# A change to a kernel

A Trainium2 kernel in raw Bass. Each change is traced through the code before it is run; then its result is given, and at the end why.

## The inputs

The reference program's inputs, by name, type and shape:

~~~text
L0_attn_x: float32 [8, 256, 128]
L0_attn_Wq: float32 [128, 128]
L0_attn_Wk: float32 [128, 128]
L0_attn_Wv: float32 [128, 128]
L0_ffn_Wg: float32 [128, 8]
L0_ffn_W1: float32 [8, 128, 512]
L0_ffn_b1: float32 [8, 512]
L0_ffn_W2: float32 [8, 512, 128]
L0_ffn_b2: float32 [8, 128]
L0_c: float32 [8, 128]
L0_wmod: float32 [128, 768]
L1_attn_W_qkv: float32 [384, 128]
L1_attn_b_qkv: float32 [384]
L1_attn_W_out: float32 [128, 128]
L1_attn_b_out: float32 [128]
L1_ffn_Wr: float32 [128, 8]
L1_ffn_br: float32 [8]
L1_ffn_W1: float32 [8, 128, 512]
L1_ffn_b1: float32 [8, 512]
L1_ffn_W2: float32 [8, 512, 128]
L1_ffn_b2: float32 [8, 128]
L1_c: float32 [8, 128]
L1_wmod: float32 [128, 768]
~~~

## The kernel

This version passes the check below. Parts that the changes do not touch are left out, as marked.

~~~python
import math
from contextlib import ExitStack
import concourse.bass as bass
from concourse import mybir
ALU = mybir.AluOpType
ACT = mybir.ActivationFunctionType
AX_X = mybir.AxisListType.X
F32 = mybir.dt.float32
BF16 = mybir.dt.bfloat16
I32 = mybir.dt.int32
P = 128
B = 8
T = 256
D = 128
N = B * T
NT = N // P
TB = T // P
E = 8
FF = 512
FC = FF // P
HEADS = 16
HD = D // HEADS
HP = HEADS // 2
BL = 64
NB = T // BL
VW = 2 * HD + 1
TOPK = 2
CAP = (N * 2 // E, math.ceil(1.2 * N / E))
NJ = [-(-c // P) for c in CAP]
ROWS = N + 4 * P
ROUNDS = 15
TRY = 3
ATT_SCALE = float(D) ** -0.5
LOC_SCALE = float(HD) ** -0.5
# ... lines 35 to 37 left out
def adaln_moe_kernel(nc, a, out):
    with ExitStack() as ctx:
        def sb(name, shape, dt=F32):
            return ctx.enter_context(nc.sbuf_tensor(name, shape, dt))
        def sem(name):
            return ctx.enter_context(nc.semaphore(name))
        bank = [ctx.enter_context(nc.psum_tensor(f"bank{i}", [P, 512], F32)) for i in range(8)]
        h_dram = [nc.dram_tensor(f"h_rows{l}", [ROWS, D], F32).ap() for l in range(2)]
        y_dram = [nc.dram_tensor(f"y_rows{l}", [ROWS, D], F32).ap() for l in range(2)]
        mod_dram = [nc.dram_tensor(f"mod_rows{l}", [B, 4 * D], F32).ap() for l in range(2)]
        ident = sb("ident", [P, P])
        ones = sb("ones", [P, P])
        ones_b = sb("ones_b", [P, P], BF16)
        upper = sb("upper", [P, P], BF16)
        same = sb("same", [P, P], BF16)
        before = sb("before", [P, P], BF16)
        causal = sb("causal", [P, 3 * P])
        iota_t = sb("iota_t", [P, P, NT], BF16)
        hi_no = sb("hi_no", [P, 4])
        spare = sb("spare", [P, 4])
        nspare = sb("nspare", [P, 4])
        minus_half = sb("minus_half", [P, TB])
        head_mask = sb("head_mask", [P, HEADS])
# ... lines 61 to 78 left out
        b2 = [sb("b2", [P, E, D])] * 2
# ... lines 80 to 86 left out
        x = sb("x", [P, NT, D])
        stats = sb("stats", [P, TB, 6])
        mean_var = sb("mean_var", [P, 4, NT, 2])
        var_eps = sb("var_eps", [P, 4, NT])
        rstd = sb("rstd", [P, 4, NT])
        z = sb("z", [P, 2, TB, D])
        hT = sb("hT", [D, 2, 2 * T])
        qk = sb("qk", [D, 2, 2, T])
# ... lines 95 to 97 left out
        row_max = sb("row_max", [P, 2, HP])
        neg_max = sb("neg_max", [P, 2, TB])
        row_sum = sb("row_sum", [P, 2, TB])
        inv_sum = sb("inv_sum", [P, 2, HP])
# ... lines 102 to 105 left out
        arena = sb("arena", [P, 2 * NB * HP * 2 * BL])
        q_mask = arena[:, :].rearrange("p (a n h k q) -> p a n h k q", a=2, n=NB, h=HP, k=2)
        hid = arena[:, 0:4096].rearrange("p (a c t) -> p a c t", a=2, c=FC)
        onehot = arena[:, 4096:6144].bitcast(BF16).rearrange("p (a t i) -> p a t i", a=2, i=NT)
        xg = arena[:, 6144:6144 + LOOK * 512].rearrange("p (a j d) -> p a j d", a=LOOK, j=4)
        v_grp = sb("v_grp", [P, 2, NB, 2, HP // 2, VW])
        o_blk = sb("o_blk", [P, 2, D // 2])
        oT = sb("oT", [D // 2, 2, 2, T])
        lg = sb("lg", [P, NT, E])
        ex = sb("ex", [P, NT, E])
# ... lines 116 to 121 stand in the diff
        junk = sb("junk", [P, TRY, P], BF16)
        cand = sb("cand", [P, TRY], I32)
        cand_x = sb("cand_x", [P, TRY], I32)
        step_i = sb("step_i", [P, ROUNDS + 1, TRY], I32)
        step_f = sb("step_f", [P, ROUNDS + 1, TRY])
# ... lines 127 to 139 left out
        hi = sb("hi", [P, E, NT])
        lo = sb("lo", [P, E, NT], BF16)
        aux = sb("aux", [P, P, 5], BF16)
# ... lines 143 to 148 left out
        gate_s = sb("gate_s", [P, E, 4])
        gate_t = sb("gate_t", [P, 2, 4])
        xgT = sb("xgT", [D, 2, 4 * P])
        o_e = sb("o_e", [P, 2, 4, D])
        y = sb("y", [P, NT, D])
# ... lines 154 to 162 left out
        s_b2_in = [sem(f"s_b2_in{i}") for i in range(2)]
# ... lines 164 to 166 left out
        s_zero_y = sem("s_zero_y")
        s_mod_out = sem("s_mod_out")
        s_h2_out = [sem(f"s_h2_out{i}") for i in range(2)]
        s_scat = sem("s_scat")
        s_x_out = sem("s_x_out")
# ... lines 172 to 177 stand in the diff
        s_ec_ready = sem("s_ec_ready")
        s_silu_ready = sem("s_silu_ready")
        s_modT_done = sem("s_modT_done")
        s_modT_ready = sem("s_modT_ready")
        s_modr_done = sem("s_modr_done")
# ... lines 183 to 202 left out
        s_sm_ready = sem("s_sm_ready")
        s_p_ready = sem("s_p_ready")
        s_tp_done = sem("s_tp_done")
        s_pt_ready = sem("s_pt_ready")
        s_pv_done = sem("s_pv_done")
# ... lines 208 to 213 stand in the diff
        s_lm_ready = sem("s_lm_ready")
        s_lp_ready = sem("s_lp_ready")
        s_lt_done = sem("s_lt_done")
        s_lt_ready = sem("s_lt_ready")
        s_lpv_done = sem("s_lpv_done")
# ... lines 219 to 224 left out
        s_ex_in = sem("s_ex_in")
# ... lines 226 to 232 left out
        s_thr_ready = sem("s_thr_ready")
# ... lines 234 to 238 left out
        s_slot_free = sem("s_slot_free")
        s_idx_ready = sem("s_idx_ready")
        s_tg_done = sem("s_tg_done")
        s_xgT_ready = sem("s_xgT_ready")
        s_f1_done = sem("s_f1_done")
# ... lines 244 to 249 stand in the diff
        def chain(eng, done):
            n = [0]
            def link(ins):
                n[0] += 1
                ins.then_inc(done, 1)
                eng.wait_ge(done, n[0])
            return link
        def batch_tiles(t, b):
# ... lines 258 to 263 stand in the diff
        @block.sync
        def _(sp):
            for l, (c, w) in enumerate((("L0_c", "L0_wmod"), ("L1_c", "L1_wmod"))):
                sp.dma_start(vec_rows[CC[l]:CC[l] + B, :], a[c]).then_inc(s_vec_in, 16)
            for l, n in enumerate(("L0_ffn_b1", "L1_ffn_b1")):
# ... lines 269 to 285 left out
            for l in range(2):
                for t, r0 in [(h_dram[l], N)] + [(y_dram[l], r0) for r0 in range(0, ROWS, 4 * P)]:
                    sp.dma_start(t[r0:r0 + 4 * P, :].rearrange("(a p) d -> p a d", p=P), zeros[:]
                                 ).then_inc(s_zero_y, 16)
            def mod_rows(l):
                sp.wait_ge(s_modr_ready, l + 1)
                sp.dma_start(mod_dram[l], mod_row[:, l, :, :].rearrange("b k d -> b (k d)")
                             ).then_inc(s_mod_out, 16)
                sp.wait_ge(s_mod_out, 16 * (l + 1))
                sp.dma_start(mod_b[l][:].rearrange("p b k d -> p (b k d)"),
                             mod_dram[l].rearrange("(o b) k -> o (b k)", o=1).partition_broadcast(P)
                             ).then_inc(s_mod_in[l], 16)
            mod_rows(0)
            sp.dma_start(w1[0][:], a["L0_ffn_W1"].rearrange("e d f -> d e f")).then_inc(s_w1_in[0], 16)
            sp.dma_start(w2[0][:], a["L0_ffn_W2"].rearrange("e (c p) d -> p e c d", p=P)).then_inc(s_w2_in[0], 16)
            sp.dma_start(b2[0][:], a["L0_ffn_b2"].rearrange("(o e) d -> o (e d)", o=1).partition_broadcast(P)
                         ).then_inc(s_b2_in[0], 16)
# ... lines 303 to 306 left out
            for l in range(2):
                hv = h_dram[l][0:N, :].rearrange("(i p) d -> p i d", p=P)
# ... lines 309 to 311 left out
                if l == 0:
                    mod_rows(1)
                yv = y_dram[l][0:N, :].rearrange("(i p) d -> p i d", p=P)
                sp.wait_ge(s_scat, 16 * scat_count(l, E))
                for b in range(B):
                    sp.dma_start(batch_tiles(y, b), batch_tiles(yv, b)).then_inc(s_y_in[b], 16)
                if l == 0:
# ... lines 319 to 321 left out
                    sp.dma_start(b2[1][:], a["L1_ffn_b2"].rearrange("(o e) d -> o (e d)", o=1)
                                 .partition_broadcast(P)).then_inc(s_b2_in[1], 16)
# ... lines 324 to 329 left out
        def _(pool):
# ... lines 331 to 338 left out
            g.affine_select(out=ident[:], in_=ident[:], compare_op=ALU.not_equal, fill=1.0, base=0,
                            pattern=[[-1, P]], channel_multiplier=1).then_inc(s_ident_set, 1)
            link(g.memset(minus_half[:], -0.5))
            g.memset(zeros[:].rearrange("p a d -> p (a d)"), 0.0).then_inc(s_zero_set, 1)
            g.memset(ones[:], 1.0)
            link(g.memset(ones_b[:], 1.0))
            link(g.memset(causal[:], 0.0))
            for c in (0, 2):
                last = g.affine_select(out=causal[:, c * P:(c + 1) * P], in_=causal[:, c * P:(c + 1) * P],
# ... lines 348 to 378 stand in the diff
                        g.memset(step_f[:, r, k:k + 1], float((TRY - k) * 4 ** (ROUNDS - 1 - r)))
                g.memset(step_f[:, ROUNDS, :], 0.0).then_inc(s_step_set, 1)
            def gate_parts(l):
                pool.wait_ge(s_val_ready, l + 1)
                if l == 1:
                    pool.wait_ge(s_slot_done, E)
                v2 = val[:].rearrange("p e i -> p (e i)")
                link(g.tensor_copy(aux[:, :, 2], v2))
                link(g.tensor_tensor(gate_r[:, 0, :], v2, aux[:, :, 2], ALU.subtract))
                link(g.tensor_copy(aux[:, :, 3], gate_r[:, 0, :]))
                link(g.tensor_tensor(gate_r[:, 1, :], gate_r[:, 0, :], aux[:, :, 3], ALU.subtract))
                g.tensor_copy(aux[:, :, 4], gate_r[:, 1, :]).then_inc(s_gate_ready, 1)
            def h2_(l, b):
# ... lines 392 to 399 left out
                cb = mod_b[l][:, b:b + 1, CB, :].to_broadcast([P, TB, D])
                sh = mod_b[l][:, b:b + 1, SB_, :].to_broadcast([P, TB, D])
                link(g.tensor_tensor(z2[:, b % 2], z2[:, b % 2], cb, ALU.mult))
                g.tensor_tensor(hb, z2[:, b % 2], sh, ALU.add).then_inc(s_h2_ready, 1)
            def qm_(b):
# ... lines 405 to 411 stand in the diff
                                           head_mask[:, h:h + 1], 1.0, ALU.mult, ALU.mult)
                last.then_inc(s_qm_ready, 1)
            def gather(l, e):
                if e == 0:
                    pool.wait_ge(s_h2_out[0], 16 * B // 2 * (l + 1))
                    pool.wait_ge(s_h2_out[1], 16 * B // 2 * (l + 1))
                    pool.wait_ge(s_zero_y, 16 * 2 * (1 + ROWS // (4 * P)))
                pool.wait_ge(s_idx_ready, E * l + e + 1)
                if E * l + e >= LOOK:
                    pool.wait_ge(s_tg_done, E * l + e + 1 - LOOK)
                for j in range(NJ[l]):
                    m = slot_rows(l, j)
                    g.indirect_dma_start(out=xg[0:m, e % LOOK, j, :], out_offset=None, in_=h_dram[l],
# ... lines 425 to 435 stand in the diff
                                         ).then_inc(s_scat, 16)
# ... lines 437 to 442 stand in the diff
                    pow_(B + st - 4)
# ... lines 444 to 449 stand in the diff
                if 0 <= st < E:
                    gather(0, st)
            for st in range(B + 6):
                if 0 <= st - 5 < B:
# ... lines 454 to 456 left out
                if 0 <= st - 1 < B:
                    qm_(st - 1)
# ... lines 459 to 467 left out
        def _(act):
# ... lines 469 to 473 left out
            def hT_(u):
# ... lines 475 to 481 left out
                else:
                    dst = hT[:, b % 2, :].rearrange("p (n k q) -> p n k q", n=NB, k=2)
                    src = bank[0][:, 0:T].rearrange("p (n q) -> p n q", n=NB).unsqueeze(2).to_broadcast([P, NB, 2, BL])
# ... lines 485 to 492 left out
            def qk_(b):
# ... lines 494 to 496 left out
                g.copy(qk[:, b % 2].rearrange("p k t -> p (k t)"), bank[2 + b % 2][:, :]).then_inc(s_qk_ready, 1)
# ... lines 498 to 514 left out
            def experts(l, fn):
                for e in range(-1, E):
                    u = E * l + e + 1
                    if e + 1 < E:
# ... lines 519 to 523 left out
                        if u >= 2:
                            act.wait_ge(s_f2_done, u - 1)
                        for c in range(FC):
                            act.wait_ge(s_f1_done, FC * u + c + 1)
                            k = B1C[l] + FC * (e + 1) + c
                            g.activation(hid[:, (e + 1) % 2, c, 0:w], bank[c % 2][:, 0:w], fn,
# ... lines 530 to 544 left out
            g.activation(ex[:], lg[:], ACT.Exp, scale=-1.0).then_inc(s_ex_ready, 1)
# ... lines 546 to 552 left out
            def vg_(b):
                act.wait_ge(s_lv_done, b + 1)
                if b >= 2:
                    act.wait_ge(s_lpv_done, NB * (b - 1))
                for k in range(2):
                    r = slice(BL * k, BL * k + BL)
                    src = bank[1][r, :].rearrange("p (g c) -> p g c", c=2 * HD)[:, :, HD * k:HD * k + HD]
                    dst = v_grp[r, b % 2].rearrange("p n h j c -> p (n h j) c")[:, :, HD * k:HD * k + HD]
# ... lines 561 to 571 left out
            def lo_(b):
                act.wait_ge(s_lo_done, NB * (b + 1))
                if b >= 2:
                    act.wait_ge(s_pr_done, b - 1)
                g.copy(oT[:, b % 2].rearrange("p h (n q) -> p n h q", n=NB),
                       bank[6][0:D // 2, :].rearrange("p (n h q) -> p n h q", n=NB, h=2)).then_inc(s_lo_ready, 1)
            for st in range(B + 8):
                for k in range(NB):
                    n = NB * st + k - 10
# ... lines 581 to 584 left out
                    if 0 <= n - 1 < NB * B:
# ... lines 586 to 590 left out
                    if 0 <= n < NB * B:
                        lexp_(n)
            act.wait_ge(s_ex_in, 1)
            g.activation(ex[:], lg[:], ACT.Exp).then_inc(s_ex_ready, 1)
            experts(1, ACT.Silu)
        @block.tensor
        def _(pe):
# ... lines 598 to 609 left out
            def mod_cols(l):
                pe.wait_ge(s_silu_ready, 1)
                pe.wait_ge(s_wmod_in[l], 16)
                if l == 1:
                    pe.wait_ge(s_pt_ready, B)
                for k in range(2):
                    ins = g.matmul(bank[5][:, k * B:(k + 1) * B], wmod[l][:, k * D:(k + 1) * D],
                                   silu_c[:, l, :], start=True, stop=True)
                ins.then_inc(s_modT_done, 1)
            def mod_rows(l):
                if l == 1:
                    pe.wait_ge(s_att_free, B)
                g.matmul(bank[6][0:B, :], silu_c[:, l, :], wmod[l][:, 2 * D:6 * D], start=True, stop=True
                         ).then_inc(s_modr_done, 1)
            mod_cols(0)
# ... lines 625 to 648 left out
            def scores(b):
# ... lines 650 to 652 left out
                for t in range(TB):
                    ins = g.matmul(bank[4][:, t * P:(2 * t + 1) * P], qk[:, b % 2, 0, t * P:(t + 1) * P],
                                   qk[:, b % 2, 1, 0:(t + 1) * P], start=True, stop=True)
# ... lines 656 to 679 left out
            def logits(l, b):
                u = B * l + b
                pe.wait_ge(s_gate_in, 48)
                pe.wait_ge(s_h2T_ready, u + 1)
                for t in range(TB):
                    ins = g.matmul(bank[7][:, t * E:(t + 1) * E], h2T[:, u % 2, t * P:(t + 1) * P], w_gate[l][:],
                                   start=True, stop=True)
# ... lines 687 to 692 stand in the diff
                    g.matmul(bank[2][:, 0:TRY], same[:], count[:], start=True, stop=True).then_inc(s_total_done, 1)
                pe.wait_ge(s_thr_ready, l + 1)
                transposes(bank[3], [thr_b[:]]).then_inc(s_thrT_done, 1)
                pe.wait_ge(s_mask_ready, l + 1)
                pb = bank[0]
                for k, m in enumerate((above, equal)):
                    c = pb[:, k * P:(k + 1) * P]
                    g.matmul(c, upper[:], m[:], start=True, stop=False)
                    g.matmul(c, cnt_b[:, k, :], before[:], start=False, stop=True)
                g.matmul(pb[:, 2 * P:3 * P], cnt_b[:, 0, :], same[:], start=True, stop=True
# ... lines 703 to 705 left out
            def slots(l, e):
                u = E * l + e
                pe.wait_ge(s_hot_ready, u + 1)
                if u >= 2:
                    pe.wait_ge(s_slot_free, u - 1)
                for i in range(NT):
                    ins = g.matmul(bank[4 + e % 2][:, 0:24], onehot[:, e % 2, :, i],
                                   slot_rhs[:, e * NT + i].rearrange("p q j -> p (q j)"),
                                   start=(i == 0), stop=(i == NT - 1))
                ins.then_inc(s_slot_done, 1)
            def tg(l, e):
                u = E * l + e
                r = e % LOOK
                before_ = sum(NJ[ll] for ll in range(l + 1) for ee in range(E)
# ... lines 720 to 723 left out
                transposes(bank[6], [xg[0:slot_rows(l, j), r, j, :] for j in range(NJ[l])]).then_inc(s_tg_done, 1)
# ... lines 725 to 733 left out
            def f2(l, e):
                u = E * l + e
                pe.wait_ge(s_w2_in[l], 16)
                if u >= 2:
                    pe.wait_ge(s_o_ready, u - 1)
# ... lines 739 to 747 stand in the diff
                    if 0 <= st < E:
                        slots(l, st)
                    if 0 <= st - 2 < E:
                        tg(l, st - 2)
                    if 0 <= st - 3 < E:
# ... lines 753 to 755 left out
            for st in range(B + 5):
# ... lines 757 to 760 left out
                if 0 <= st - 3 < B:
                    pv(st - 3)
                if 0 <= st - 5 < B:
                    logits(0, st - 5)
                if 0 <= st - 1 < B:
# ... lines 766 to 772 stand in the diff
                if st - 3 == B - 1:
                    mod_cols(1)
                    mod_rows(1)
            def turn_weights():
                pe.wait_ge(s_wqkv_in, 32)
# ... lines 778 to 786 left out
            def k_(b):
# ... lines 788 to 790 left out
                for i in range(2):
                    ins = g.matmul(bank[1][:, i * T:(i + 1) * T], w_qkvT[:, i, :],
                                   hT[:, b % 2, :].rearrange("p (n k q) -> p n k q", n=NB, k=2)[:, :, 0, :],
                                   start=True, stop=True)
                ins.then_inc(s_qkv_done, 1)
            def v_(b):
                pe.wait_ge(s_lqk_ready, b + 1)
                for n in range(NB):
                    h = hT[:, b % 2, n * 2 * BL:(n + 1) * 2 * BL]
                    ins = g.matmul(bank[1][:, n * D:(n + 1) * D], h, w_qkvT[:, 2, :], start=True, stop=True)
                ins.then_inc(s_lv_done, 1)
# ... lines 802 to 807 stand in the diff
                    ins = g.matmul(bank[2 + n % 2][:, hp * BL:(hp + 1) * BL],
                                   q_mask[:, b % 2, k, hp].rearrange("p h q -> p (h q)"),
                                   qk[:, b % 2, 1, k * BL:(k + 1) * BL], start=True, stop=True)
                ins.then_inc(s_ls_done, 1)
            def lt(n):
# ... lines 813 to 816 left out
            def lpv(n):
                b, k = n // NB, n % NB
# ... lines 819 to 822 left out
                for j in range(HP // 2):
                    ins = g.matmul(bank[5][:, j * 2 * VW:(j + 1) * 2 * VW], probT[:, n % 2, j * P:(j + 1) * P],
                                   v_grp[:, b % 2, k, :, j, :], start=True, stop=True)
                ins.then_inc(s_lpv_done, 1)
            def lo(n):
                b, k = n // NB, n % NB
# ... lines 829 to 843 left out
            for st in range(B + 8):
                for k in range(NB):
                    n = NB * st + k - 9
# ... lines 847 to 850 left out
                    if 0 <= n - 3 < NB * B:
                        lpv(n - 3)
                    if 0 <= n - 2 < NB * B:
# ... lines 854 to 856 left out
                    if 0 <= n - 4 < NB * B:
# ... lines 858 to 862 left out
                    if 0 <= n < NB * B:
# ... lines 864 to 869 left out
        def _(dve):
# ... lines 871 to 875 left out
            link(g.tensor_scalar(silu_t[:], silu_t[:], 1.0, None, ALU.add))
            link(g.reciprocal(silu_t[:], silu_t[:]))
            g.tensor_tensor(silu_c[:], silu_t[:], vec_cols[:, CC[0]:CC[0] + 2 * B].rearrange("p (l b) -> p l b", l=2),
                            ALU.mult).then_inc(s_silu_ready, 1)
            def layer_stats(u):
# ... lines 881 to 889 left out
                g.tensor_scalar(var_eps[:, n, TB * b:TB * b + TB], mean_var[:, n, TB * b:TB * b + TB, 1], EPS, None,
                                ALU.add).then_inc(s_mv_ready[n], 1)
            def normalise(u, dst):
                n, b = u // B, u % B
                dve.wait_ge(s_rstd_ready[n], b + 1)
                for t in range(TB):
                    i = TB * b + t
                    ins = g.tensor_scalar(dst[:, b % 2, t, :], x[:, i, :], mean_var[:, n, i, 0:1],
                                          rstd[:, n, i:i + 1], ALU.subtract, ALU.mult)
# ... lines 899 to 907 left out
            def mod_cols(l):
                dve.wait_ge(s_modT_done, l + 1)
                g.tensor_copy(shift_scale[:, l, 0, :], bank[5][:, 0:B])
                g.tensor_scalar(shift_scale[:, l, 1, :], bank[5][:, B:2 * B], 1.0, None, ALU.add
                                ).then_inc(s_modT_ready, 1)
            def mod_rows(l):
                dve.wait_ge(s_modr_done, l + 1)
                r = mod_row[:, l]
                link(g.tensor_copy(r.rearrange("b k d -> b (k d)"), bank[6][0:B, :]))
                gates = r[:, 0:4:3, :]
                g.tensor_scalar(r[:, CB, :], r[:, CB, :], 1.0, None, ALU.add)
                link(g.tensor_scalar(mod_sgn[:, l], gates, 0.0, 2.0, ALU.is_ge, ALU.mult))
                link(g.tensor_scalar(mod_sgn[:, l], mod_sgn[:, l], -1.0, None, ALU.add))
                link(g.tensor_tensor(gates, gates, mod_sgn[:, l], ALU.mult))
                g.scalar_tensor_tensor(out=gates, in0=gates, scalar=0.25, in1=mod_sgn[:, l],
                                       op0=ALU.max, op1=ALU.mult).then_inc(s_modr_ready, 1)
            def mask_(b):
# ... lines 925 to 928 left out
                for t in range(TB):
                    c = slice(t * P, (2 * t + 1) * P)
                    ins = g.tensor_tensor_reduce(out=prob[:, b % 2, c], in0=bank[4][:, c], in1=causal[:, c], scale=1.0,
                                                 scalar=NEG, op0=ALU.add, op1=ALU.max,
                                                 accum_out=row_max[:, b % 2, t:t + 1])
                link(ins)
                g.tensor_scalar(neg_max[:, b % 2, :], row_max[:, b % 2, 0:TB], -ATT_SCALE, None, ALU.mult
                                ).then_inc(s_sm_ready, 1)
            def x_causal(b):
# ... lines 938 to 940 left out
                for t in range(TB):
                    ins = g.scalar_tensor_tensor(out=att[:, b % 2, t, :], in0=bank[6][:, t * D:(t + 1) * D],
                                                 scalar=inv_sum[:, b % 2, t:t + 1], in1=mod_b[0][:, b, GA, :],
                                                 op0=ALU.mult, op1=ALU.mult)
                ins.then_inc(s_att_free, 1)
                dve.wait_ge(s_att_free, b + 1)
                link(g.tensor_tensor(batch_tiles(x, b), batch_tiles(x, b), att[:, b % 2], ALU.add))
            def lg_(l, b):
                dve.wait_ge(s_lg_done, B * l + b + 1)
                src, dst = bank[7][:, 0:TB * E].rearrange("p (t e) -> p t e", e=E), batch_tiles(lg, b)
                if l == 0:
                    ins = g.tensor_copy(dst, src)
                else:
                    ins = g.tensor_tensor(dst, src, b_gate[:].unsqueeze(1).to_broadcast([P, TB, E]), ALU.add)
                ins.then_inc(s_lg_ready, 1)
            def x_experts(l, b):
                dve.wait_ge(s_y_in[b], 16 * (l + 1))
                gb = mod_b[l][:, b:b + 1, GB, :].to_broadcast([P, TB, D])
                link(g.tensor_tensor(batch_tiles(y, b), batch_tiles(y, b), gb, ALU.mult))
                ins = g.tensor_tensor(batch_tiles(x, b), batch_tiles(x, b), batch_tiles(y, b), ALU.add)
# ... lines 961 to 964 left out
            def values_sigmoid():
                dve.wait_ge(s_ex_ready, 1)
                link(g.tensor_scalar(ex[:], ex[:], 1.0, None, ALU.add))
                link(g.reciprocal(val[:].rearrange("p e i -> p i e"), ex[:]))
            def values_top2():
                def per_token(t):
# ... lines 971 to 978 stand in the diff
                link(g.tensor_tensor(ex[:], ex[:], per_token(tok_r[:]), ALU.mult))
                for i in range(NT):
# ... lines 981 to 995 stand in the diff
                                            in1=ex[:], op0=ALU.add, op1=ALU.add))
            def search(l):
                g.memset(junk[:, 0, 0:1], 0.0).then_inc(s_val_ready, 1)
                dve.wait_ge(s_val_ready, l + 1)
# ... lines 1000 to 1006 left out
                for r in range(ROUNDS):
                    for k in range(TRY):
                        ins = g.tensor_scalar(junk[:, k, :], valT[:], cand[:, k:k + 1].bitcast(F32), None, ALU.is_ge, ALU.add,
# ... lines 1010 to 1014 left out
                    link(g.scalar_tensor_tensor(out=fails[:], in0=bank[2][:, 0:TRY], scalar=float(CAP[l]),
                                                in1=step_f[:, r, TRY - 1:TRY].to_broadcast([P, TRY]),
                                                op0=ALU.is_lt, op1=ALU.mult, accum_out=clear_f[:]))
                    link(g.tensor_copy(clear[:], clear_f[:]))
                    link(g.tensor_tensor(cand[:], cand_x[:], clear[:].to_broadcast([P, TRY]), ALU.bitwise_xor))
                g.tensor_scalar(thr_b[:], ones[:], thr, None, ALU.mult).then_inc(s_thr_ready, 1)
                g.tensor_scalar(junk[:, 0, :], valT[:], thr, None, ALU.is_gt, ALU.add, accum_out=cnt2[:, 0:1])
                link(g.tensor_scalar(junk[:, 1, :], valT[:], thr, None, ALU.is_equal, ALU.add, accum_out=cnt2[:, 1:2]))
                for k in range(2):
                    g.tensor_scalar(cnt_b[:, k, :], ones_b[:], cnt2[:, k:k + 1], None, ALU.mult)
                v2 = val[:].rearrange("p e i -> p (e i)")
                dve.wait_ge(s_thrT_done, l + 1)
                g.tensor_tensor(above[:], v2, bank[3][:, 0:P], ALU.is_gt)
                g.tensor_tensor(equal[:], v2, bank[3][:, 0:P], ALU.is_equal).then_inc(s_mask_ready, 1)
# ... lines 1029 to 1031 left out
                link(g.tensor_scalar(room[:], bank[0][:, 2 * P:3 * P], -1.0, float(CAP[l]), ALU.mult, ALU.add))
                g.tensor_tensor(pos[:], n_equal, room[:], ALU.min)
                link(g.tensor_tensor(fits[:], n_equal, room[:], ALU.is_lt))
                g.tensor_tensor(pos[:], n_above, pos[:], ALU.add)
                link(g.tensor_tensor(chosen[:], equal[:], fits[:], ALU.mult))
                h2d = hi[:].rearrange("p e i -> p (e i)")
                g.tensor_scalar(h2d, pos[:], float(P), None, ALU.is_ge)
                link(g.tensor_tensor(chosen[:], chosen[:], above[:], ALU.add))
                for k in range(2, NJ[l]):
                    link(g.scalar_tensor_tensor(out=h2d, in0=pos[:], scalar=float(k * P), in1=h2d,
                                                op0=ALU.is_ge, op1=ALU.add))
                g.scalar_tensor_tensor(out=lo[:].rearrange("p e i -> p (e i)"), in0=h2d, scalar=-float(P),
                                       in1=pos[:], op0=ALU.mult, op1=ALU.add)
                link(g.scalar_tensor_tensor(out=h2d, in0=chosen[:], scalar=-64.0, in1=h2d, op0=ALU.mult, op1=ALU.add))
            def slot_columns(l, e):
                c = slice(e * NT, (e + 1) * NT)
# ... lines 1048 to 1053 stand in the diff
                                     aux[:, c, :].unsqueeze(3).to_broadcast([P, NT, 5, 4]), ALU.mult))
            def onehots(l, e):
                u = E * l + e
                if u >= 2:
                    dve.wait_ge(s_slot_done, u - 1)
                g.tensor_tensor(onehot[:, e % 2], iota_t[:], lo[:, e, :].unsqueeze(1).to_broadcast([P, P, NT]),
                                ALU.is_equal).then_inc(s_hot_ready, 1)
            def slot_info(l, e):
# ... lines 1062 to 1064 left out
                if l == 1:
                    dve.wait_ge(s_scat, 16 * scat_count(l, 0))
                g.tensor_copy(slot[:, k].rearrange("p q j -> p (q j)"), bank[4 + k][:, 0:24]
                              ).then_inc(s_slot_free, 1)
                dve.wait_ge(s_slot_free, u + 1)
                g.scalar_tensor_tensor(out=row_f[:, k], in0=slot[:, k, 2, :], scalar=float(P), in1=slot[:, k, 1, :],
                                       op0=ALU.mult, op1=ALU.add)
                g.tensor_tensor(gate_t[:, k], slot[:, k, 3, :], slot[:, k, 4, :], ALU.add)
                link(g.tensor_tensor(row_g[:, k], slot[:, k, 0, :], nspare[:], ALU.mult))
                g.tensor_tensor(gate_s[:, e, :], gate_t[:, k], slot[:, k, 5, :], ALU.add)
                link(g.tensor_tensor(row_g[:, k], row_g[:, k], spare[:], ALU.add))
                g.tensor_tensor(row_idx[:, e, :], row_f[:, k], row_g[:, k], ALU.add).then_inc(s_idx_ready, 1)
            def expert_out(l, e):
                u = E * l + e
                dve.wait_ge(s_f2_done, u + 1)
                dve.wait_ge(s_b2_in[l], 16)
                if E * l + e >= 2:
                    dve.wait_ge(s_scat, 16 * scat_count(l, max(e - 1, 0)))
                dve.wait_ge(s_idx_ready, u + 1)
                ps, full = bank[2 + e % 2], CAP[l] // P
                last = slot_rows(l, NJ[l] - 1)
                for r, j0, j1 in ((P, 0, full), (last, full, NJ[l])):
                    if j1 > j0:
                        ins = g.tensor_tensor(o_e[0:r, e % 2, j0:j1, :],
                                              ps[0:r, j0 * D:j1 * D].rearrange("p (j d) -> p j d", d=D),
                                              b2[l][0:r, e:e + 1, :].to_broadcast([r, j1 - j0, D]), ALU.add)
                link(ins)
                for j in range(NJ[l]):
                    r = slot_rows(l, j)
# ... lines 1094 to 1107 stand in the diff
                        slot_info(l, st)
# ... lines 1109 to 1123 stand in the diff
                    mask_(st - 2)
                if 0 <= st - 3 < B:
# ... lines 1126 to 1131 stand in the diff
            search(0)
            experts(0)
            dve.wait_ge(s_bo_ready, 1)
            dve.wait_ge(s_bout_in, 16)
            g.tensor_tensor(bo_row[:], bo_row[:], b_out[:], ALU.add)
            def lqk_(b):
                dve.wait_ge(s_qkv_done, B + b + 1)
                if b >= 2:
                    dve.wait_ge(s_ls_done, NB * (b - 1))
                for i in range(2):
# ... lines 1142 to 1147 stand in the diff
                    dve.wait_ge(s_lt_done, n - 1)
                ps = bank[2 + n % 2][:, :].rearrange("p (h m) -> p h m", m=BL)
                link(g.tensor_reduce(row_max[:, n % 2, :], ps, AX_X, ALU.max))
                g.tensor_tensor(prob[:, n % 2, :].rearrange("p (h m) -> p h m", m=BL), ps,
                                row_max[:, n % 2, :].unsqueeze(2).to_broadcast([P, HP, BL]), ALU.subtract
                                ).then_inc(s_lm_ready, 1)
            def lnorm_(n):
# ... lines 1155 to 1157 left out
                ps = bank[5][:, 0:HP // 2 * 2 * VW].rearrange("p (j h c) -> p j h c", h=2, c=VW)
                inv = inv_sum[:, n % 2, :].rearrange("p (j k) -> p j k", k=2)
                link(g.reciprocal(inv, ps[:, :, :, 2 * HD]))
                for h in range(2):
                    r = slice(BL * h, BL * h + BL)
                    ins = g.tensor_tensor(o_blk[r, n % 2, :].rearrange("p (j k d) -> p j k d", k=2, d=HD),
                                          ps[r, :, h, 0:2 * HD].rearrange("p j (k d) -> p j k d", d=HD),
                                          inv[r].unsqueeze(3).to_broadcast([BL, HP // 2, 2, HD]), ALU.mult)
                ins.then_inc(s_ln_ready, 1)
            def x_local(b):
                dve.wait_ge(s_pr_done, b + 1)
                dve.wait_ge(s_mod_in[1], 16)
                g.tensor_tensor(att[:, b % 2], bank[0][:, 0:T].rearrange("p (t d) -> p t d", d=D),
                                bo_row[:].unsqueeze(1).to_broadcast([P, TB, D]), ALU.add).then_inc(s_ap_ready, 1)
                dve.wait_ge(s_ap_ready, b + 1)
                ga = mod_b[1][:, b:b + 1, GA, :].to_broadcast([P, TB, D])
                link(g.tensor_tensor(att[:, b % 2], att[:, b % 2], ga, ALU.mult))
                link(g.tensor_tensor(batch_tiles(x, b), batch_tiles(x, b), att[:, b % 2], ALU.add))
            for st in range(B + 8):
                for k in range(NB):
                    n = NB * st + k - 10
                    if k == 0 and 0 <= st < B:
                        x_experts(0, st)
                    if k == 1 and 0 <= st - 7 < B:
                        lg_(1, st - 7)
                    if k == 1 and 0 <= st - 5 < B:
# ... lines 1184 to 1189 stand in the diff
                        lmax_(n)
                    if k == 2 and 0 <= st - 4 < B:
                        x_local(st - 4)
                    if k == 2 and 0 <= st < B:
                        z_(1, st)
                    if 0 <= n - 2 < NB * B:
# ... lines 1196 to 1219 left out
~~~

## The check

Each version is built for the chip and then run in the instruction-level simulator with its race detector on. The run must end, and the outputs must be finite and agree with the reference within bounds. A version can fail by a data race, a semaphore race, a deadlock, NaN or inf, wrong values, a read of memory that it has not written, or a refusal by the build. The simulator fills memory that was never written with NaN and refuses most reads of bytes that still belong to an earlier tile.

## Change 1, to the kernel above

~~~diff
--- before.py
+++ after.py
@@ -116,6 +116,9 @@
         tmp_a = sb("tmp_a", [P, NT, E])
         tmp_b = sb("tmp_b", [P, NT, E])
         tok_r = sb("tok_r", [P, NT])
+        eq_a = sb("eq_a", [P, NT, 4 + E])
+        eq_b = sb("eq_b", [P, NT, 4 + E])
+        eq_c = sb("eq_c", [P, NT, 4 + E])
         top8 = sb("top8", [P, NT, E])
         val = sb("val", [P, E, NT])
         valT = sb("valT", [P, P])
@@ -172,6 +175,7 @@
         s_zero_set = sem("s_zero_set")
         s_ident_set = sem("s_ident_set")
         s_causal_set = sem("s_causal_set")
+        s_masks_set = sem("s_masks_set")
         s_const_set = sem("s_const_set")
         s_vecT_done = sem("s_vecT_done")
         s_vecT_ready = sem("s_vecT_ready")
@@ -208,6 +212,7 @@
         s_att_free = sem("s_att_free")
         s_lqk_ready = sem("s_lqk_ready")
         s_qm_ready = sem("s_qm_ready")
+        s_qm_half = sem("s_qm_half")
         s_lv_done = sem("s_lv_done")
         s_vg_ready = sem("s_vg_ready")
         s_ls_done = sem("s_ls_done")
@@ -244,6 +249,8 @@
         s_hid_ready = sem("s_hid_ready")
         s_f2_done = sem("s_f2_done")
         s_o_ready = sem("s_o_ready")
+        s_f2_tile = sem("s_f2_tile")
+        s_o_tile = sem("s_o_tile")
         s_dve_c = sem("s_dve_c")
         s_pool_c = sem("s_pool_c")
         s_act_c = sem("s_act_c")
@@ -258,6 +265,8 @@
             return t[:, TB * b:TB * b + TB, :]
         def scat_count(l, e):
             return l * E * NJ[0] + e * NJ[l]
+        def tiles_before_last(l):
+            return l * (NJ[0] - 1)
         def slot_rows(l, j):
             return min(P, CAP[l] - P * j)
         block = ctx.enter_context(nc.Block())
@@ -348,31 +357,34 @@
                                        compare_op=ALU.is_ge, fill=NEG, base=0, pattern=[[-1, P]], channel_multiplier=1)
             last.then_inc(s_causal_set, 1)
             pow_(0)
-            g.iota(iota_t[:], [[1, P], [0, NT]], base=0, channel_multiplier=0, allow_small_or_imprecise_dtypes=True)
-            g.iota(hi_no[:], [[1, 4]], base=-64, channel_multiplier=0, allow_small_or_imprecise_dtypes=True)
-            g.iota(aux[:, :, 0], [[0, P]], base=0, channel_multiplier=1, allow_small_or_imprecise_dtypes=True)
-            g.iota(aux[:, :, 1].rearrange("p (e i) -> p e i", e=E), [[0, E], [1, NT]], base=0, channel_multiplier=0,
-                   allow_small_or_imprecise_dtypes=True)
-            g.iota(spare[:], [[P, 4]], base=N, channel_multiplier=1, allow_small_or_imprecise_dtypes=True)
-            g.iota(nspare[:], [[-P, 4]], base=-N, channel_multiplier=-1, allow_small_or_imprecise_dtypes=True)
-            link(g.memset(v_grp[:].rearrange("p a n h j c -> p (a n h j c)"), 0.0))
-            for k in range(2):
-                link(g.memset(v_grp[BL * k:BL * k + BL, :, :, k, :, 2 * HD:VW].rearrange("p a n j c -> p (a n) (j c)"),
-                              1.0))
-            g.affine_select(out=upper[:], in_=ones_b[:], compare_op=ALU.is_gt, fill=0.0, base=0,
-                            pattern=[[1, P]], channel_multiplier=-1)
-            sv = same[:].rearrange("p (e i) -> p e i", e=E)
-            link(g.affine_select(out=sv, in_=ones_b[:].rearrange("p (e i) -> p e i", e=E), compare_op=ALU.is_ge,
-                                 fill=0.0, base=0, pattern=[[-NT, E], [0, NT]], channel_multiplier=1))
-            link(g.affine_select(out=sv, in_=sv, compare_op=ALU.is_ge, fill=0.0, base=NT - 1,
-                                 pattern=[[NT, E], [0, NT]], channel_multiplier=-1))
-            g.affine_select(out=before[:], in_=same[:], compare_op=ALU.is_gt, fill=0.0, base=0,
-                            pattern=[[1, P]], channel_multiplier=-1)
-            link(g.affine_select(out=head_mask[:], in_=ones[:, 0:HEADS], compare_op=ALU.is_ge, fill=0.0, base=0,
-                                 pattern=[[-HD, HEADS]], channel_multiplier=1))
-            link(g.affine_select(out=head_mask[:], in_=head_mask[:], compare_op=ALU.is_ge, fill=0.0, base=HD - 1,
-                                 pattern=[[HD, HEADS]], channel_multiplier=-1))
-            g.memset(ones[:, 0:1], 1.0).then_inc(s_const_set, 1)
+            def routing_masks():
+                g.affine_select(out=upper[:], in_=ones_b[:], compare_op=ALU.is_gt, fill=0.0, base=0,
+                                pattern=[[1, P]], channel_multiplier=-1)
+                sv = same[:].rearrange("p (e i) -> p e i", e=E)
+                link(g.affine_select(out=sv, in_=ones_b[:].rearrange("p (e i) -> p e i", e=E), compare_op=ALU.is_ge,
+                                     fill=0.0, base=0, pattern=[[-NT, E], [0, NT]], channel_multiplier=1))
+                link(g.affine_select(out=sv, in_=sv, compare_op=ALU.is_ge, fill=0.0, base=NT - 1,
+                                     pattern=[[NT, E], [0, NT]], channel_multiplier=-1))
+                g.affine_select(out=before[:], in_=same[:], compare_op=ALU.is_gt, fill=0.0, base=0,
+                                pattern=[[1, P]], channel_multiplier=-1).then_inc(s_masks_set, 1)
+            def later_constants():
+                g.iota(iota_t[:], [[1, P], [0, NT]], base=0, channel_multiplier=0, allow_small_or_imprecise_dtypes=True)
+                g.iota(hi_no[:], [[1, 4]], base=-64, channel_multiplier=0, allow_small_or_imprecise_dtypes=True)
+                g.iota(aux[:, :, 0], [[0, P]], base=0, channel_multiplier=1, allow_small_or_imprecise_dtypes=True)
+                g.iota(aux[:, :, 1].rearrange("p (e i) -> p e i", e=E), [[0, E], [1, NT]], base=0, channel_multiplier=0,
+                       allow_small_or_imprecise_dtypes=True)
+                g.iota(spare[:], [[P, 4]], base=N, channel_multiplier=1, allow_small_or_imprecise_dtypes=True)
+                g.iota(nspare[:], [[-P, 4]], base=-N, channel_multiplier=-1, allow_small_or_imprecise_dtypes=True)
+                link(g.memset(v_grp[:].rearrange("p a n h j c -> p (a n h j c)"), 0.0))
+                for k in range(2):
+                    link(g.memset(v_grp[BL * k:BL * k + BL, :, :, k, :, 2 * HD:VW].rearrange("p a n j c -> p (a n) (j c)"),
+                                  1.0))
+                for t in (eq_a, eq_b, eq_c):
+                    g.memset(t[:, :, 0:4], 0.0)
+                link(g.affine_select(out=head_mask[:], in_=ones[:, 0:HEADS], compare_op=ALU.is_ge, fill=0.0, base=0,
+                                     pattern=[[-HD, HEADS]], channel_multiplier=1))
+                g.affine_select(out=head_mask[:], in_=head_mask[:], compare_op=ALU.is_ge, fill=0.0, base=HD - 1,
+                                pattern=[[HD, HEADS]], channel_multiplier=-1).then_inc(s_const_set, 1)
             def steps():
                 for r in range(ROUNDS):
                     for k in range(TRY):
@@ -405,7 +417,7 @@
                 pool.wait_ge(s_lqk_ready, b + 1)
                 if b >= 2:
                     pool.wait_ge(s_ls_done, NB * (b - 1))
-                for h in range(HEADS):
+                for h in range(HEADS if b >= 2 else HP):
                     half, hp = h // HP, h % HP
                     last = g.tensor_scalar(q_mask[:, b % 2, :, hp, half, :],
                                            qk[:, b % 2, 0, :].rearrange("p (n q) -> p n q", n=NB),
@@ -425,11 +437,16 @@
                                          in_offset=bass.IndirectOffsetOnAxis(ap=row_idx[0:m, e, j:j + 1], axis=0)
                                          ).then_inc(s_gath[e % LOOK], 16)
             def scatter(l, e):
-                pool.wait_ge(s_o_ready, E * l + e + 1)
+                if e < E - 1:
+                    pool.wait_ge(s_o_ready, E * l + e + 1)
                 if E * l + e >= 1:
                     pool.wait_ge(s_scat, 16 * scat_count(l, e))
                 for j in range(NJ[l]):
                     m = slot_rows(l, j)
+                    if e == E - 1 and j < NJ[l] - 1:
+                        pool.wait_ge(s_o_tile, tiles_before_last(l) + j + 1)
+                    if e == E - 1 and j == NJ[l] - 1:
+                        pool.wait_ge(s_o_ready, E * (l + 1))
                     g.indirect_dma_start(out=y_dram[l],
                                          out_offset=bass.IndirectOffsetOnAxis(ap=row_idx[0:m, e, j:j + 1], axis=0),
                                          in_=o_e[0:m, e % 2, j, :], in_offset=None, compute_op=ALU.add
@@ -437,6 +454,8 @@
             for st in range(B + 6):
                 if st == 4:
                     steps()
+                if st == 6:
+                    routing_masks()
                 if 0 <= st - 5 < B:
                     h2_(0, st - 5)
                 if 0 <= st - 4 < B:
@@ -444,6 +463,7 @@
                 if 1 <= st < B:
                     pow_(st)
             gate_parts(0)
+            later_constants()
             for st in range(E + 5):
                 if 0 <= st - 5 < E:
                     scatter(0, st - 5)
@@ -687,6 +707,7 @@
                 ins.then_inc(s_lg_done, 1)
             def search(l):
                 pe.wait_ge(s_val_ready, l + 1)
+                pe.wait_ge(s_masks_set, 1)
                 transposes(bank[0], [val[:].rearrange("p e i -> p (e i)")]).then_inc(s_valT_done, 1)
                 for r in range(ROUNDS):
                     pe.wait_ge(s_count_ready, ROUNDS * l + r + 1)
@@ -739,9 +760,16 @@
                 pe.wait_ge(s_hid_ready, FC * (u + 1))
                 for j in range(NJ[l]):
                     m = slot_rows(l, j)
+                    if e < E - 1:
+                        o = bank[2 + e % 2][0:m, j * D:(j + 1) * D]
+                    else:
+                        pe.wait_ge(s_slot_free, u + 1)
+                        o = bank[4 + j][0:m, 0:D]
                     for c in range(FC):
-                        ins = g.matmul(bank[2 + e % 2][0:m, j * D:(j + 1) * D], hid[:, e % 2, c, j * P:j * P + m],
+                        ins = g.matmul(o, hid[:, e % 2, c, j * P:j * P + m],
                                        w2[l][:, e, c, :], start=(c == 0), stop=(c == FC - 1))
+                    if e == E - 1 and j < NJ[l] - 1:
+                        ins.then_inc(s_f2_tile, 1)
                 ins.then_inc(s_f2_done, 1)
             def experts(l):
                 for st in range(E + 3):
@@ -766,7 +794,7 @@
                     qkv(st - 1)
                 if 0 <= st < B:
                     tz(st)
-                if st == 1:
+                if st == 0:
                     mod_rows(0)
                 if 0 <= st - 2 < B:
                     tp(st - 2)
@@ -802,6 +830,7 @@
             def lscores(n):
                 b, k = n // NB, n % NB
                 pe.wait_ge(s_qm_ready, b + 1)
+                pe.wait_ge(s_qm_half, min(b + 1, 2))
                 if n >= 2:
                     pe.wait_ge(s_lm_ready, n - 1)
                 for hp in range(HP):
@@ -971,8 +1000,7 @@
                     return t.unsqueeze(2).to_broadcast([P, NT, E])
                 dve.wait_ge(s_lg_ready, 2 * B)
                 link(g.tensor_reduce(tok_r[:], lg[:], AX_X, ALU.max))
-                link(g.tensor_tensor(lg[:], lg[:], per_token(tok_r[:]), ALU.subtract))
-                g.memset(tmp_b[:], 0.0).then_inc(s_ex_in, 1)
+                g.tensor_tensor(lg[:], lg[:], per_token(tok_r[:]), ALU.subtract).then_inc(s_ex_in, 1)
                 dve.wait_ge(s_ex_ready, 2)
                 link(g.tensor_reduce(tok_r[:], ex[:], AX_X, ALU.add))
                 link(g.reciprocal(tok_r[:], tok_r[:]))
@@ -981,15 +1009,15 @@
                     ins = g.max(top8[:, i, :], ex[:, i, :])
                 link(ins)
                 second = top8[:, :, TOPK - 1:TOPK].to_broadcast([P, NT, E])
-                link(g.tensor_tensor(tmp_a[:], ex[:], second, ALU.is_gt))
-                link(g.tensor_tensor(tmp_b[:], ex[:], second, ALU.is_equal))
-                link(g.tensor_reduce(tok_r[:], tmp_a[:], AX_X, ALU.add))
-                link(g.tensor_scalar(tok_r[:], tok_r[:], -1.0, float(TOPK), ALU.mult, ALU.add))
-                link(g.memset(lg[:, :, 0], 0.0))
-                for e in range(1, E):
-                    link(g.tensor_tensor(lg[:, :, e], lg[:, :, e - 1], tmp_b[:, :, e - 1], ALU.add))
-                link(g.tensor_tensor(lg[:], lg[:], per_token(tok_r[:]), ALU.is_lt))
-                link(g.tensor_tensor(tmp_b[:], tmp_b[:], lg[:], ALU.mult))
+                g.tensor_tensor(tmp_a[:], ex[:], second, ALU.is_gt)
+                link(g.tensor_tensor(eq_a[:, :, 4:], ex[:], second, ALU.is_equal))
+                g.tensor_reduce(tok_r[:], tmp_a[:], AX_X, ALU.add)
+                link(g.tensor_tensor(eq_b[:, :, 4:], eq_a[:, :, 4:], eq_a[:, :, 3:3 + E], ALU.add))
+                g.tensor_scalar(tok_r[:], tok_r[:], -1.0, float(TOPK), ALU.mult, ALU.add)
+                link(g.tensor_tensor(eq_c[:, :, 4:], eq_b[:, :, 4:], eq_b[:, :, 2:2 + E], ALU.add))
+                link(g.tensor_tensor(lg[:], eq_c[:, :, 4:], eq_c[:, :, 0:E], ALU.add))
+                link(g.tensor_tensor(lg[:], lg[:], per_token(tok_r[:]), ALU.is_le))
+                link(g.tensor_tensor(tmp_b[:], eq_a[:, :, 4:], lg[:], ALU.mult))
                 link(g.tensor_tensor(tmp_a[:], tmp_a[:], tmp_b[:], ALU.add))
                 link(g.tensor_tensor(ex[:], ex[:], tmp_a[:], ALU.mult))
                 link(g.scalar_tensor_tensor(out=val[:].rearrange("p e i -> p i e"), in0=tmp_a[:], scalar=-1.0,
@@ -1048,6 +1076,7 @@
                 if l == 1:
                     dve.wait_ge(s_slot_done, E)
                 dve.wait_ge(s_gate_ready, l + 1)
+                dve.wait_ge(s_const_set, 1)
                 link(g.tensor_tensor(slot_rhs[:, c, 0, :], hi[:, e, :].unsqueeze(2).to_broadcast([P, NT, 4]),
                                      hi_no[:].unsqueeze(1).to_broadcast([P, NT, 4]), ALU.is_equal))
                 link(g.tensor_tensor(slot_rhs[:, c, 1:6, :], slot_rhs[:, c, 0:1, :].to_broadcast([P, NT, 5, 4]),
@@ -1094,14 +1123,34 @@
                     ins = g.tensor_scalar(o_e[0:r, e % 2, j, :], o_e[0:r, e % 2, j, :], gate_s[0:r, e, j:j + 1], None,
                                           ALU.mult)
                 ins.then_inc(s_o_ready, 1)
+            def last_expert_out(l):
+                e = E - 1
+                dve.wait_ge(s_b2_in[l], 16)
+                dve.wait_ge(s_scat, 16 * scat_count(l, e - 1))
+                dve.wait_ge(s_idx_ready, E * (l + 1))
+                for j in range(NJ[l]):
+                    r = slot_rows(l, j)
+                    if j < NJ[l] - 1:
+                        dve.wait_ge(s_f2_tile, tiles_before_last(l) + j + 1)
+                    else:
+                        dve.wait_ge(s_f2_done, E * (l + 1))
+                    link(g.tensor_tensor(o_e[0:r, e % 2, j, :], bank[4 + j][0:r, 0:D], b2[l][0:r, e, :], ALU.add))
+                    ins = g.tensor_scalar(o_e[0:r, e % 2, j, :], o_e[0:r, e % 2, j, :], gate_s[0:r, e, j:j + 1], None,
+                                          ALU.mult)
+                    if j < NJ[l] - 1:
+                        ins.then_inc(s_o_tile, 1)
+                    else:
+                        ins.then_inc(s_o_ready, 1)
             def experts(l):
                 for st in range(E + 5):
                     if st == 0:
                         slot_columns(l, 0)
                     if 0 <= st < E:
                         onehots(l, st)
-                    if 0 <= st - 5 < E:
+                    if 0 <= st - 5 < E - 1:
                         expert_out(l, st - 5)
+                    if st - 5 == E - 1:
+                        last_expert_out(l)
                     if 0 <= st + 1 < E:
                         slot_columns(l, st + 1)
                     if 0 <= st < E:
@@ -1109,15 +1158,12 @@
             for st in range(B + 6):
                 if st == 1:
                     mod_cols(0)
-                if st == 2:
-                    mod_rows(0)
                 if 0 <= st < B:
                     layer_stats(st)
+                if st == 1:
+                    mod_rows(0)
                 if 0 <= st - 4 < B:
                     z2_(0, st - 4)
-                if st - 4 == B - 1:
-                    mod_cols(1)
-                    mod_rows(1)
                 if 0 <= st < B:
                     z_(0, st)
                 if 0 <= st - 2 < B:
@@ -1126,6 +1172,9 @@
                     x_causal(st - 3)
                 if 0 <= st - 5 < B:
                     lg_(0, st - 5)
+                if st - 4 == B - 1:
+                    mod_cols(1)
+                    mod_rows(1)
                 if 0 <= st - 3 < B:
                     layer_stats(B + st - 3)
             values_sigmoid()
@@ -1142,6 +1191,13 @@
                     ins = g.tensor_scalar(qk[:, b % 2, i, :], bank[1][:, i * T:(i + 1) * T],
                                           vec_cols[:, BQC + i:BQC + i + 1], None, ALU.add)
                 ins.then_inc(s_lqk_ready, 1)
+            def qm_(b):
+                dve.wait_ge(s_lqk_ready, b + 1)
+                for hp in range(HP):
+                    ins = g.tensor_scalar(q_mask[:, b % 2, :, hp, 1, :],
+                                          qk[:, b % 2, 0, :].rearrange("p (n q) -> p n q", n=NB),
+                                          head_mask[:, HP + hp:HP + hp + 1], None, ALU.mult)
+                ins.then_inc(s_qm_half, 1)
             def lmax_(n):
                 dve.wait_ge(s_ls_done, n + 1)
                 if n >= 2:
@@ -1184,6 +1240,8 @@
                         z2_(1, st - 5)
                     if k == 1 and 0 <= st - 1 < B:
                         lqk_(st - 1)
+                        if st - 1 < 2:
+                            qm_(st - 1)
                     if k == 3 and 0 <= st - 4 < B:
                         layer_stats(3 * B + st - 4)
                     if 0 <= n < NB * B:
~~~

### Trace

1. The diff, hunk by hunk.
- New SBUF `eq_a`, `eq_b`, `eq_c`, each [P, 16, 12] fp32 (768 B per partition, 2304 B together).
- New semaphores `s_masks_set`, `s_qm_half`, `s_f2_tile`, `s_o_tile`; helper `tiles_before_last`.
- Pool: constants split into `routing_masks` (at st == 6) and `later_constants` (after `gate_parts(0)`); final `ones` memset dropped; eq pads zeroed.
- Pool `qm_`: for b < 2 only heads 0 to 7.
- Pool `scatter`: last expert waits per tile.
- PE: `search` waits `s_masks_set`; `f2` of the last expert goes to banks 4+j; `mod_rows(0)` at st 0; `lscores` waits `s_qm_half`.
- DVE: `values_top2` uses a shifted-add prefix; `slot_columns` waits `s_const_set`; `last_expert_out` is new; `mod_rows(0)` and layer-1 mod moved; `qm_` is new.

2. Space. 2304 B per partition is small growth and the total cannot be formed from the printed lines. The new tensors are fp32, start at partition 0, and are used by Pool and DVE only.

3. Do the moved masks reach PE in time? `upper`, `same`, `before` are read in PE `search`, which now has `pe.wait_ge(s_masks_set, 1)`. The increment sits on the last `affine_select`, behind the linked writes of `same`. Pool reaches st == 6 after `h2_(0,0)`, and nothing before it waits on `search`. This closes for both layers.

4. Do the later constants reach their readers? `iota_t`, `hi_no`, `aux` columns 0 and 1, `spare`, `nspare` are read in DVE `slot_columns`, `onehots`, `slot_info`. The first of them is `slot_columns(l, 0)`, with `dve.wait_ge(s_const_set, 1)`. Pool arrives there after `gate_parts(0)`, whose wait is `s_val_ready` >= 1, incremented at the top of DVE `search(0)`; no cycle follows. `gate_parts` writes `aux` columns 2 to 4, apart from the iotas. The first `head_mask` select is linked, so the second reads finished data.

`v_grp` is overwritten by ACT `vg_` after `s_lv_done`, which needs `s_lqk_ready` from DVE, past its const wait. Any further wait on `s_const_set` in left-out lines cannot be checked; an early one, ahead of or inside the layer-0 loop, could block.

5. `mod_rows(0)`. PE at st 0: `tz(0)` and then the bank 6 matmul. DVE at st 0 issues `layer_stats(0)` and `z_(0,0)`; at st 1 `mod_cols(0)`, `layer_stats(1)`, then a wait for `s_modr_done` >= 1. `tz(0)` needs only the st 0 output of DVE, so the wait ends. The next visible writer of bank 6 is `pv(0)`, which needs the probabilities from `mask_(0)`, issued by DVE at st 2 behind the bank 6 read. Ordered.

6. The layer-1 mod move. PE issues it at st 10 after `s_pt_ready` >= 8 and `s_att_free` >= 8. DVE gives `s_att_free` 8 in `x_causal(7)` at st 10 and reads banks 5 and 6 at st 11, now behind `lg_(0,6)`. PE issued `logits(0,5)` at st 10 before the mod and `logits(0,6)` at st 11. Does `lg_(0,6)` starve? `logits(0,6)` needs `s_h2T_ready`, fed from `z2_(0,6)` at DVE st 10 through Pool; nothing there waits for the layer-1 mod. Both waits are met.

7. The prefix. With pads 0: `eq_b[e]` = eq[e]+eq[e-1] from slice 3:11; `eq_c` adds slice 2:10, covering e-3..e; the last add takes 0:8, covering e-7..e. For e = 7 that is all eight; for e = 0 it is eq[0] alone. The inclusive count `is_le` room equals the old exclusive `is_lt` wherever eq is 1, and elsewhere the product with `eq_a` is 0. Pads of all three are zeroed before `s_const_set`, on which DVE waited in layer 0.

RAW pairs: `tmp_a` is followed by the linked `eq_a` before its reduce; `tok_r` by the linked `eq_b` before its rescale, and by `eq_c` before its use. Each has an intervening DVE op with a completion wait. `s_ex_in` now fires on the subtract itself, whose completion ACT needs. `tmp_b` is written before it is read, so the dropped memset costs nothing.

8. Last-expert PSUM. NJ = [4, 3]: banks 4 to 7 in layer 0, 4 to 6 in layer 1, each [m, 128], m = 52 for the last layer-1 tile. One group per bank, so `start` clears nobody else's bits, as the Trainium skill's PSUM page describes the zero region.

Banks 4 and 5: DVE's slot reads are finished by `pe.wait_ge(s_slot_free, u + 1)` (8, then 16). Bank 6: `tg(l,7)` fills it, and its evacuation precedes f1 of expert 7 through xgT, hence `s_hid_ready` >= 4(u+1). Bank 7: DVE's logit reads precede `search(0)`, for which PE waits.

First writers of these banks after layer 0: `lt`, `lpv`, `lo` and `t2` for layer 1 follow x, which follows the scatters. `turn_weights` only shows `pe.wait_ge(s_wqkv_in, 32)`; its bank and call site are left out. If it followed `experts(0)` in bank 4 to 7 it could meet DVE's last reads. That stays open.

9. Counts. `s_f2_tile` rises 3 times in layer 0 and 2 in layer 1; waits are 1, 2, 3, then 4, 5 (`tiles_before_last(1)` = 3). The last tile uses `s_f2_done` 8 and 16. `s_o_tile` mirrors this; `s_o_ready` still rises once per expert, so `f2`'s wait u-1 keeps its meaning.

DVE's `s_scat` wait is for experts 0 to 5, the previous owners of `o_e[:, 1]`. Pool issues expert 6 only after those landed, so no later DMA can fill that count. Pool's last scatter waits for experts 0 to 6, then tile by tile; DVE writes other j slices meanwhile. `gate_s` and the indices are behind `s_idx_ready` 8(l+1).

10. `qm_` split. `q_mask[0]` covers arena 0:4096 (`hid`), `q_mask[1]` covers 4096:8192 (`onehot`, `xg`). DVE's first write comes after its own wait for `s_f2_done` 8, behind every f2, tg and slots read. DVE writes half 1 with `head_mask` columns 8 to 15, Pool half 0 with 0 to 7: disjoint.

`lscores` for b = 0 waits `s_qm_half` >= 1, for b >= 1 waits 2. Pool `qm_(2)` rewrites both halves after `s_ls_done` >= 4, which follows `s_qm_half` 1; b = 3 needs 8, which follows 2. `qm_` on DVE waits only for DVE's own `s_lqk_ready`, so no cycle. In layer 1, overwriting by `hid`, `onehot` and `xg` follows PE's reads through `s_ls_done` and the later chain.

11. Weighing. No printed line gives a fault. The riskiest new access is DVE's read of banks 4+j in layer 0; its start is closed by `s_slot_free`, `s_f2_tile` and `s_f2_done`, while its end against `turn_weights` rests on left-out lines. If something fails, a PSUM conflict there ranks first, with a space refusal behind it. The forecast is a pass.

Verdict before the run: it passes the check (chance of passing: 71 in 100).

### Result

The version passed the check.

## Why change 1 passed

A near version failed with a data race:

~~~text
RaceCondition: Single-core race (core 0)
READ(ones) without proper synchronization with prior op WRITE(ones) which is Pool instruction #116, but this READ is only synchronized with Pool instructions through #96.
Prior Instruction I-352 :  PL Memset wait:S[s_pool_c]>=23 out=[dt.float32@ones_set:[[128, 128], [1, 1]]] mode=Const constant=1065353216  update:S[s_const_set]++1
[cut]
~~~

From that version to this one:

~~~diff
--- before.py
+++ after.py
@@ -384,7 +384,6 @@
                 link(g.affine_select(out=head_mask[:], in_=ones[:, 0:HEADS], compare_op=ALU.is_ge, fill=0.0, base=0,
                                      pattern=[[-HD, HEADS]], channel_multiplier=1))
-                link(g.affine_select(out=head_mask[:], in_=head_mask[:], compare_op=ALU.is_ge, fill=0.0, base=HD - 1,
-                                     pattern=[[HD, HEADS]], channel_multiplier=-1))
-                g.memset(ones[:, 0:1], 1.0).then_inc(s_const_set, 1)
+                g.affine_select(out=head_mask[:], in_=head_mask[:], compare_op=ALU.is_ge, fill=0.0, base=HD - 1,
+                                pattern=[[HD, HEADS]], channel_multiplier=-1).then_inc(s_const_set, 1)
             def steps():
                 for r in range(ROUNDS):
~~~

The easiest place to break was `ones`. `later_constants()` now runs after `gate_parts(0)`, which waits for `s_val_ready`; DVE `search(0)` raises that semaphore at its top and carries on. From there Pool and DVE run side by side, and DVE issues `g.tensor_scalar(thr_b[:], ones[:], thr, None, ALU.mult)` with no printed wait on the late constants; `s_const_set` is awaited in `slot_columns`, after the search.

The near version kept `g.memset(ones[:, 0:1], 1.0).then_inc(s_const_set, 1)` at the end of that late block. The message names this memset, Pool instruction #116 on `ones_set`, one column wide, and says the read was synchronized only through #96. The reader is not named; the `thr_b` line is the likely one.

The memset only carried the increment and rewrote 1.0. This version puts `.then_inc(s_const_set, 1)` on the second `head_mask` select, so Pool's late block only reads `ones`; the one printed write left is the early `g.memset(ones[:], 1.0)`.

In the kernel before the change the same memset was harmless: Pool issued it ahead of its `h2_` work, on which the logits and so `search(0)` depend.

The deciding rule comes from the message: a read must be synchronized with a prior write to the same bytes, even one that rewrites the same value.

The trace in hindsight. Step 1 records "final `ones` memset dropped", but no later step asks what the memset would have done in the late block, so the nearest risk was not closed. Step 4 came closest: it lists the late constants and their readers without `ones`.

Step 9 is false in "experts 0 to 5, the previous owners of `o_e[:, 1]`": with `e % 2`, only experts 1, 3 and 5 used that half. Its conclusion stands, since the wait covers all six.

Step 8's open doubt about `turn_weights`, and step 4's about further waits on `s_const_set`, rested on left-out lines. The run shows no fault from either in the simulator; the chip was not run.

To carry over. When a block of constant writes is moved later in an engine's stream, check each write in it, including one that serves only to carry a semaphore increment, against readers on other engines that can now run beside it.
